# A change to a kernel

A Trainium2 kernel in raw Bass. Each change is traced through the code before it is run; then its result is given, and at the end why.

## The inputs

From the reference program:

~~~python
kernel_name = 'mk_flamingo_gated_d2_seqx_r8_ba0e2f'
~~~

The reference program's inputs, by name, type and shape:

~~~text
x: float32 [8, 56, 128]
ctx_1024: float32 [8, 1500, 128]
g_xattn: float32 [2]
g_ffn: float32 [2]
L0_ffn_w_q: float32 [128, 1024]
L0_ffn_keys: float32 [8, 32, 2, 64]
L0_ffn_w_down: float32 [8192, 128]
L0_ffn_w_up: float32 [8192, 128]
L1_xattn_Wq: float32 [128, 128]
L1_xattn_bq: float32 [128]
L1_xattn_Wk: float32 [128, 128]
L1_xattn_bk: float32 [128]
L1_xattn_Wv: float32 [128, 128]
L1_xattn_bv: float32 [128]
L1_xattn_Wo: float32 [128, 128]
L1_xattn_bo: float32 [128]
L1_ffn_W_router: float32 [128, 8]
L1_ffn_b_router: float32 [8]
L1_ffn_W1: float32 [8, 128, 512]
L1_ffn_b1: float32 [8, 512]
L1_ffn_W2: float32 [8, 512, 128]
L1_ffn_b2: float32 [8, 128]
~~~

## The kernel

This version passes the check below. Parts that the changes do not touch are left out, as marked.

~~~python
from contextlib import ExitStack
import concourse.bass as bass
from concourse import mybir
ALU = mybir.AluOpType
ACT = mybir.ActivationFunctionType
AX_X = mybir.AxisListType.X
F32 = mybir.dt.float32
BF16 = mybir.dt.bfloat16
F16 = mybir.dt.float16
I32 = mybir.dt.int32
U32 = mybir.dt.uint32
P = 128
BIG = 1.0e20
EPS = 1.0e-5
def view(ap, dims, offset=0):
    return bass.AP(tensor=ap.tensor, offset=ap.offset + offset, ap=[list(ap.ap[0])] + dims)
def build_gated_layers(nc, x_T, ctx_T, ctx_nat, g_xattn, g_ffn, weights, fold_w, w_tab, W1, W2, out):
    NB, NJ, D = out.shape
    NI = ctx_T.shape[1] // NB
    TOK = NB * NJ
    LB = P // NB
    C = 100
    NS = NI // C
    assert NS * C == NI and NS < LB and D == P
    BS = LB * (NJ + NS - 2)
    assert NI <= 2048
    STEPS = NJ + NS - 1
    PADJ = NS - 1
    JW = NJ + PADJ
    SLOT = C + 1
    OFF = float(NS * SLOT + 1)
    NEVER = 4096.0
    assert 2 * LB * SLOT - OFF <= 2048
    PIECE = 500
    NPIECE = NI // PIECE
    SPP = PIECE // C
    PAIRS = NB // 2
    UN = NPIECE * PAIRS
    J64 = P // 2
    SQ_RING, D_RING = 3, 3
    TB = 5
    NTB = STEPS // TB
    assert NTB * TB == STEPS
    KRING = 4
    STORES = 8
    FIRST_VALUE_HOP = 6
    DT_STEPS = PIECE // C
    NHK, NK = 8, 32
    FOLD = fold_w.shape[1] // 3 * 2
    NH = 16
    DH = D // NH
    HQ = NH * NJ
    NCH = -(-NI // P)
    VT, VTW = NH // 2, 2 * DH + 1
    VW = VT * VTW
    UNITS = NH // 2 * NPIECE
    PRODUCTS = ((0, 0), (1, 0), (2, 0), (0, 2), (0, 1), (1, 1))
    NPR = len(PRODUCTS) * 2 * DH
    KPIECE = 375
    KPB = NI // KPIECE
    NKP = NB * KPB
    KBANKS = (4, 5, 6, 7)
    KEYS_OF_CHUNK = [0, 1] + 7 * [3] + 5 * [2]
    KEY_STEPS = [range(sum(KEYS_OF_CHUNK[:k]), sum(KEYS_OF_CHUNK[:k + 1])) for k in range(NTB)]
    assert KPIECE * KPB == NI and KRING == len(KBANKS) and NKP == sum(KEYS_OF_CHUNK)
    MAXROW_AT = 10
    LEAD = 4
    DUE = [min(3 * (g + 1), 2 * (g + 1) + LEAD, (NB - 1) * UNITS) for g in range(NB * NCH)]
    assert all(DUE[b * NCH + MAXROW_AT - 1] >= (b + 1) * UNITS for b in range(NB - 1))
    NE, F = W1.shape[0], W1.shape[2]
    FC = F // P
    TT = TOK // 4
    CUT = 3 * TT
    LN_COLS = ((0, TOK),) + 3 * ((0, CUT), (CUT, TOK))
    LN_BANK = (0, 0, 7, 0, 3, 0, 3)
    PAIR_COLS = ((0, 2 * NJ), (2 * NJ, TOK))
    CODES = [(k * TB, TB) for k in range(NTB - 1)] + [(STEPS - TB, TB - 1), (STEPS - 1, 1)]
    NCODES = len(CODES)
    TILES = (range(3), range(3, 4))
    assert CUT % NJ == 0
    with ExitStack() as ctx:
        def sb(name, shape, dt=F32):
            return ctx.enter_context(nc.sbuf_tensor(name, shape, dt))
        def sem(name):
            return ctx.enter_context(nc.semaphore(name))
        banks = ctx.enter_context(nc.psum_tensor("banks", [P, 8, 512], F32))
        ps = [banks[:, i, :] for i in range(8)]
        ctxT = sb("ctxT", [P, NB * NI])
        N_DIST, N_NAT, N_JUMP, N_R = NB * BS + P, 4 * NS * D, NJ * C, (STEPS + 1) * SLOT
# ... lines 90 to 93 left out
        work = sb("work", [P, 10 * TB * C + TB * SLOT])
        N_B = TB * C
        NVALS = NCH * NB * VW + 32
# ... lines 97 to 99 left out
        KQW = -(-3 * KPIECE // 2)
# ... lines 101 to 105 left out
        NW = NS * D
# ... lines 107 to 110 left out
        nat = [arena[0:C, o:o + NW] for o in (o_n0, o_n1, o_n1 + NW)] + \
            [ctxT[0:C, i * NW:(i + 1) * NW] for i in range(NB - 3)]
        assert 8 * N_B + KQW <= 10 * N_B
        R = arena[:, o_R:]
        mring = work[:, 0:2 * N_B]
        dts = work[:, 2 * N_B:4 * N_B]
        rise = [work[:, (4 + a) * N_B:(5 + a) * N_B] for a in range(2)]
        left = [work[:, 6 * N_B + a * N_B // 2:6 * N_B + (a + 1) * N_B // 2].bitcast(F16) for a in range(2)]
        rises = work[:, 7 * N_B:7 * N_B + N_B // 2].bitcast(F16)
        o_nv = 8 * N_B + KQW
        never = [w.bitcast(F16) for w in (work[:, 7 * N_B + N_B // 2:8 * N_B], work[:, o_nv:o_nv + N_B // 2])]
        assert o_nv + N_B // 2 <= 10 * N_B
        gate = work[:, 10 * N_B:]
        taken = 0
        def later(rows, n, dt=F32):
            nonlocal taken
            words = n if dt == F32 else -(-n // 2)
            ap = work[0:rows, taken:taken + words]
            taken += words
            assert taken <= 10 * N_B + TB * SLOT
            return ap if dt == F32 else ap.bitcast(dt)
        steps16 = sb("steps16", [P, TB * SLOT], F16)
        o_sd = SQ_RING * 2 * PIECE
        o_xm = o_sd + D_RING * PIECE
# ... lines 135 to 137 left out
        xn2 = jump[:, o_xm + NB * J64:o_xm + 2 * NB * J64].rearrange("p (b j) -> p b j", b=NB)
        assert o_xm + 2 * NB * J64 <= N_JUMP
        bbc = sb("bbc", [P, PAIRS])
        ident = sb("ident", [P, P])
        wts = sb("wts", [P, weights.shape[1]])
        at = 0
        def weight(n):
            nonlocal at
            at += n
            return wts[:, at - n:at]
# ... lines 148 to 150 left out
        bvAB, Wr, b1s, b2s, brB = weight(2), weight(W1.shape[0]), weight(NE * F // P), weight(NE), weight(NE)[0:TT, :]
        assert at == weights.shape[1]
        key_parts = nc.dram_tensor("key_parts", (NB, 3, P, NI), BF16, kind="Internal").ap()
        G = 2 * DH
        meanw = sb("meanw", [P, P])
        ones = sb("ones", [P, P])
        blk = sb("blk", [P, P])
        first = sb("first", [P, NB])
        pidx = sb("pidx", [P, 1], I32)
        lane_i = sb("lane_i", [P, 1], I32)
        lane = sb("lane", [P, 1])
        twice = sb("twice", [P, SLOT * 2])
        one16 = sb("one16", [P, P], F16)
        never16 = sb("never16", [P, P], F16)
        minusb = sb("minusb", [P, P], BF16)
        rowc2 = sb("rowc2", [C, NS])
        rowc21 = sb("rowc21", [C, NS])
        acc = sb("acc", [P, STEPS], F16)
        blk16 = sb("blk16", [P, P], F16)
        e_last = sb("e_last", [P, 1])
        ZW = STEPS + 1
        zt = mring[:, 0:NB * ZW].rearrange("p (b j) -> p b j", b=NB)
        hit_at = mring[:, NB * ZW:NB * ZW + 2 * SLOT]
        EB = work[0:C, 6 * N_B:6 * N_B + NB * ZW].rearrange("c (b j) -> c b j", b=NB)
        assert NB * ZW + 2 * SLOT <= 2 * N_B and NB * ZW <= 2 * N_B
        Pm = R[0:C, 0:2 * NS * 2 * NJ].rearrange("c (r s n) -> c r s n", r=2, s=NS)
        U = work[:, 8 * N_B:8 * N_B + NB // 2 * D].rearrange("p (t d) -> p t d", d=D)
        o_am = 8 * N_B + NB // 2 * D
        A_RING = 6
        Am = work[0:C, o_am:o_am + A_RING * 2 * NJ].rearrange("c (a n) -> c a n", a=A_RING)
        g4 = sb("g4", [P, 4])
        gt = sb("gt", [P, 4])
        x_tok = sb("x_tok", [TT, 4, D])
        xT = sb("xT", [P, TOK])
        xc = sb("xc", [P, TOK])
        xsq = sb("xsq", [P, TOK])
        rstd = sb("rstd", [P, TOK])
        xnT = sb("xnT", [P, TOK])
        epsc = sb("epsc", [P, 1])
        pad0 = sb("pad0", [P, 1])
        warm = sb("warm", [P, 1])
        left_last = sb("left_last", [P, C], F16)
        SUM_BANK = (6, 7, 5, 4)
        foldw = arena[:, o_fold:o_fold + FOLD + FOLD // 2]
# ... lines 195 to 209 left out
        KPW = NH // 2 * NI // 2
        kp_words = [ctxT[:, 0:KPW], ctxT[:, KPW:2 * KPW], arena[:, o_kp:o_kp + KPW]]
        KP = [w.bitcast(BF16).rearrange("p (m i) -> p m i", m=NH // 2) for w in kp_words]
        assert o_kp + 4 * NHK * 2 * D <= o_R + N_R and KPW <= 4 * NHK * 2 * D
        QP = arena[:, o_att + 2 * HQ:o_att + 6 * HQ].bitcast(BF16).rearrange(
            "p (m b n) -> p m b n", m=NH // 2, b=NB)
        Qm = Pt.rearrange("p r n -> p (r n)")[:, 0:2 * TOK]
        hm = sb("hm", [P, 2])
        QS = later(P, 3 * 2 * TOK, BF16).rearrange("p (x n) -> p x n", x=3)
# ... lines 219 to 223 left out
        both = arena[:, o_att + 6 * HQ:o_att + 6 * HQ + 8 * NJ]
        assert o_att + 6 * HQ + 8 * NJ <= N_DIST + N_NAT + N_JUMP + N_R
        o_pick = o_att + 6 * HQ + 8 * NJ
        picks = arena[:, o_pick:o_pick + NH // 2 * 3 * NPR // 2].bitcast(BF16).rearrange(
            "p (m x n) -> p m x n", m=NH // 2, x=3)
        assert o_pick + NH // 2 * 3 * NPR // 2 == o_kp
        masked = later(P, 8 * NJ)
        num = masked[:, 0:4 * NJ].rearrange("p (i a q) -> p i a q", i=2, a=2)
        OAB = QS.rearrange("p x n -> p (x n)").bitcast(F32)[:, 0:2 * TOK].rearrange("p (a n) -> p a n", a=2)
# ... lines 233 to 286 left out
        s_eb = sem("hops_spread")
        s_ebc = sem("hops_spread_copied")
        s_ex = sem("rows_summed")
        s_u = sem("sums_copied")
        s_uT = sem("sums_transposed")
        s_gate = sem("gates_ready")
        s_natfree = sem("nat_used")
        s_out = sem("out_stored")
        s_tabs = sem("attention_tables_step")
        s_lane32 = sem("row_of_quarter_ready")
        s_et = sem("expert_tables_step")
        s_kx = [sem(f"key_part_rounded{x}") for x in range(3)]
        s_kr = [sem(f"key_part_taken_off{x}") for x in range(2)]
        s_kd = [sem(f"key_parts_stored{r}") for r in range(STORES)]
        s_kpl = [[sem(f"key_parts_loaded{r}_{half}") for half in range(2)] for r in range(3)]
        s_am = sem("path_starts_ready")
        s_pm = sem("path_masks_ready")
        s_qs = sem("queries_split")
        s_ql = sem("query_parts_laid")
        s_qpa = sem("query_parts_copied_by_act")
        s_qpv = sem("query_parts_copied_by_dve")
        s_picks = sem("row_picks_ready")
        s_one = sem("ones_rows_ready")
        s_wqT = sem("memory_query_weights_loaded")
        s_vz = sem("value_tiles_filled")
        s_fold = sem("keys_folded")
        s_fold_sb = sem("folded_keys_copied")
        s_xr = sem("hidden_state_updated")
# ... lines 315 to 361 left out
        def piece(a, u):
            n, g = u // PAIRS, u % PAIRS
            return a.rearrange("p (b i) -> p b i", b=NB)[:, 2 * g:2 * g + 2, n * PIECE:(n + 1) * PIECE]
        def rises_of(k):
            o = N_B - C if k == NCODES - 1 else 0
            return rises[:, o:o + CODES[k][1] * C]
        def left_of(k):
            return left_last[:, :] if k == NCODES - 1 else left[k % 2][:, 0:CODES[k][1] * C]
# ... lines 370 to 372 left out
        def _(sp):
# ... lines 374 to 377 left out
            def store_keys(n):
                sp.wait_ge(s_kx[2], n + 1)
                i = n % KPB * KPIECE
                sp.dma_start(key_parts[n // KPB, :, :, i:i + KPIECE].rearrange("x p i -> p x i"),
                             kq[n % STORES]).then_inc(s_kd[n % STORES], 16)
# ... lines 383 to 394 left out
            def load_key_parts(b):
                for c, (kx, _) in enumerate(PRODUCTS):
                    if b < 2 and c >= 2:
                        sp.wait_ge(s_kpl[b][c % 2], 16 * (c // 2))
                    sp.dma_start(KP[b % 3][c:NPR:len(PRODUCTS), :, :],
                                 key_parts[b, kx].rearrange("(m r) i -> r m i", r=2 * DH)
                                 ).then_inc(s_kpl[b % 3][c % 2], 16)
            for r in range(STORES):
                sp.wait_ge(s_kd[r], 16 * len(range(r, NKP, STORES)))
            sp.wait_ge(s_ex, NB // 2)
            for b in range(2):
                load_key_parts(b)
# ... lines 407 to 419 left out
        def _(pool):
            n = 0
            def done(ins):
                nonlocal n
                n += 1
                ins.then_inc(s_pool, 1)
# ... lines 426 to 474 left out
            for t in range(4):
                pool.wait_ge(s_idx, t + 1)
                for h in range(NHK):
                    c = t * NHK + h
                    nc.gpsimd.indirect_dma_start(
                        out=gath[:, t, h, :], out_offset=None, in_=w_tab[:, :],
                        in_offset=bass.IndirectOffsetOnAxis(ap=idx[:, c:c + 1], axis=0)).then_inc(s_gath[t], 16)
            pool.wait_ge(s_t, 10)
            pool.wait_ge(s_ex, NB // 2)
            nc.gpsimd.memset(ctxT[NPR:P, 0:2 * KPW], 1.0 + 0x3F80 / 2.0 ** 23).then_inc(s_one, 1)
            pool.wait_ge(s_otok, 4)
# ... lines 486 to 497 left out
            def step(ins):
                nonlocal steps
                steps += 1
                ins.then_inc(s_nst, 1)
                pool.wait_ge(s_nst, steps)
# ... lines 503 to 520 left out
        def _(act):
# ... lines 522 to 525 left out
            def squares(u):
                act.wait_ge(s_ctx[u], 16)
                if u >= SQ_RING:
                    act.wait_ge(s_dot, u - SQ_RING + 1)
                nc.scalar.activation(sqT[:, u % SQ_RING, :, :], piece(ctxT, u), ACT.Square).then_inc(s_sq, 1)
            def dist_of(u):
                n, g = u // PAIRS, u % PAIRS
                act.wait_ge(s_turn, u + 1)
                nc.scalar.activation(view(dist[:, :], [[JW, SPP], [BS, 2], [1, NJ]], 2 * g * BS + n * SPP * JW + PADJ),
                                     view(ps[2 + 4 * (u % 2)][0:C, :], [[P, SPP], [J64, 2], [1, NJ]]), ACT.Sqrt
                                     ).then_inc(s_dist, 1)
            squares(0)
            act.wait_ge(s_mw, 1)
            for i, (lo, hi) in enumerate(PAIR_COLS):
                act.wait_ge(s_var, i + 1)
                nc.scalar.activation(rstd[:, lo:hi], ps[i][:, lo:hi], ACT.Sqrt, bias=epsc[:, 0:1]).then_inc(s_std, 1)
            squares(1)
            squares(2)
            def lane_distances(q):
                act.wait_ge(s_dt, q + 1)
                if q >= 2:
                    act.wait_ge(s_scan, DT_STEPS * (q - 1))
                nc.scalar.activation(dts[:, (q % 2) * PIECE:(q % 2 + 1) * PIECE], ps[q % 2][:, 0:PIECE],
                                     ACT.Copy).then_inc(s_dtc, 1)
            def key_step(n):
                if n < NKP:
# ... lines 552 to 554 left out
                    nc.scalar.activation(kq[n % STORES][:, 0, :], ps[KBANKS[n % KRING]][:, 0:KPIECE], ACT.Identity,
                                         bias=cols[:, 1:2]).then_inc(s_kx[0], 1)
                for x in (1, 2):
                    m = n - x
                    if 0 <= m < NKP:
                        act.wait_ge(s_kr[x - 1], m + 1)
                        nc.scalar.activation(kq[m % STORES][:, x, :], ps[KBANKS[m % KRING]][:, 0:KPIECE], ACT.Identity,
                                             bias=cols[:, 1:2]).then_inc(s_kx[x], 1)
            def rise_signs(k):
                act.wait_ge(s_rise, k + 1)
                if k >= 1:
                    act.wait_ge(s_nv, min(k, NTB - 1))
                nc.scalar.activation(rises_of(k), rise[k % 2][:, 0:CODES[k][1] * C], ACT.Sign).then_inc(s_sgn, 1)
            for u in range(UN):
                if u % PAIRS == 1 and u > 1:
                    lane_distances(u // PAIRS - 1)
                dist_of(u)
# ... lines 572 to 593 left out
            for n in range(NCH // 4 * NB):
                b, i = n // (NCH // 4), n % (NCH // 4)
                act.wait_ge(s_vp, n + 1)
                tail = NI - (NCH - 1) * P if i == NCH // 4 - 1 else P
                for r, c0, c1 in ((P, 0, 4),) if tail == P else ((P, 0, 3), (tail, 3, 4)):
                    dst = vals[0:r, (b * NCH + 4 * i + c0) * VW:(b * NCH + 4 * i + c1) * VW].rearrange(
                        "p (c g w) -> p c g w", g=VT, w=VTW)
                    last = nc.scalar.activation(
                        dst[:, :, :, 0:2 * DH],
                        ps[4 + n % 4][0:r, c0 * D:c1 * D].rearrange("p (c g w) -> p c g w", g=VT, w=2 * DH),
                        ACT.Copy)
                last.then_inc(s_vc, 1)
            def path_starts(g):
                for s in range(NS):
                    i = g * NS + s
                    if i >= A_RING:
                        act.wait_ge(s_pm, i - A_RING + 1)
                    nc.scalar.activation(Am[:, i % A_RING, :].rearrange("c (b j) -> c b j", j=NJ),
                                         EB[:, 2 * g:2 * g + 2, s:s + NJ], ACT.Relu, scale=-1.0,
                                         bias=rowc21[:, s:s + 1]).then_inc(s_am, 1)
            def path_sums(g):
                act.wait_ge(s_ex, g + 1)
                for par in range(2):
                    nc.scalar.activation(U[64 * par:64 * par + NJ, g, :], ps[SUM_BANK[g]][64 * par:64 * par + NJ, 0:D],
                                         ACT.Copy).then_inc(s_u, 1)
            act.wait_ge(s_ebc, 2)
            path_starts(0)
            act.wait_ge(s_fold, 1)
            nc.scalar.activation(fold[:, :], ps[3], ACT.Copy).then_inc(s_fold_sb, 1)
            for g in range(1, NB // 2):
                path_starts(g)
            for g in range(NB // 2):
                path_sums(g)
            def deviation(k):
                lo, hi = LN_COLS[k]
                act.wait_ge(s_var, k + 2)
                nc.scalar.activation(rstd[:, lo:hi], ps[LN_BANK[k]][:, lo:hi], ACT.Sqrt, bias=epsc[:, 0:1]
                                     ).then_inc(s_std, 1)
            for part, tiles in enumerate(TILES):
                deviation(1 + part)
                act.wait_ge(s_xnk, part + 1)
                t0, t1 = tiles[0], tiles[-1] + 1
                nc.scalar.activation(x_tok[:, t0:t1, :], ps[4 + part][0:TT, t0 * D:t1 * D].rearrange(
                    "p (t d) -> p t d", d=D), ACT.Copy).then_inc(s_xnc, 1)
            def gelu(t):
                act.wait_ge(s_hcol, t + 1)
                nc.scalar.activation(hcol[:, t, :], hcol[:, t, :], ACT.Gelu).then_inc(s_gelu, 1)
# ... lines 641 to 644 left out
            def maxima_rows(b):
                act.wait_ge(s_nmt, b + 1)
                nc.scalar.activation(QP[NPR:NPR + 3, :, b, :], maxrows[b % 2], ACT.Copy).then_inc(s_nmc, 1)
            def head_sums(b):
                act.wait_ge(s_pv, NCH * (b + 1))
                if b >= 1:
                    act.wait_ge(s_ob, b)
                nc.scalar.activation(Osb.rearrange("p a m q -> p (a m q)"), ps[6 + b % 2][:, 0:4 * NJ], ACT.Copy
                                     ).then_inc(s_oc, 1)
            def denominators(b):
                act.wait_ge(s_den, b + 1)
                nc.scalar.activation(both[:, 4 * NJ:8 * NJ], ps[6 + b % 2][:, 256:256 + 4 * NJ], ACT.Copy
                                     ).then_inc(s_dnc, 1)
            def query_rows(half, m, bank):
                act.wait_ge(s_ql, half * NH // 2 + m + 1)
                nc.scalar.activation(QP[0:NPR, m, half * NB // 2:(half + 1) * NB // 2, :],
                                     ps[bank][0:NPR, 0:TOK].rearrange("p (b n) -> p b n", n=2 * NJ), ACT.Copy
                                     ).then_inc(s_qpa, 1)
# ... lines 663 to 667 left out
            for b in range(NB):
                for c in range(NCH):
                    if c == 4 and b >= 1:
                        denominators(b - 1)
                    g = b * NCH + c
                    rows = min(P, NI - c * P)
                    act.wait_ge(s_s2, g + 1)
                    if g >= 2:
                        act.wait_ge(s_pv, g - 1)
                    nc.scalar.activation(
                        Pt[0:rows, g % 2, :].rearrange("p (a n) -> p a n", a=2),
                        banks[0:rows, 2 + 2 * (g % 2):4 + 2 * (g % 2), 0:HQ // 2], ACT.Exp,
                        scale=float(DH) ** -0.5).then_inc(s_exp, 1)
                    if c == 1 and b >= 1:
                        head_sums(b - 1)
# ... lines 683 to 687 left out
            def hidden(i):
                act.wait_ge(s_h, i + 1)
                if i >= 4:
                    act.wait_ge(s_yu, i - 3)
                nc.scalar.activation(hT[:, i % 4, :], ps[5 + i % 2][:, 0:TOK], ACT.Relu, bias=b1s[:, i:i + 1]
                                     ).then_inc(s_hc, 1)
            hidden(0)
# ... lines 695 to 715 left out
        def _(ve):
            n = 0
            def link(ins):
                nonlocal n
                n += 1
                ins.then_inc(s_dve, 1)
                ve.wait_ge(s_dve, n)
# ... lines 723 to 726 left out
            nc.vector.memset(xn2, 0.0).then_inc(s_xmz, 1)
            nc.vector.memset(e_last[:, :], 2.0 * (NS * SLOT - 1) - OFF)
            nc.vector.memset(view(dist[:, :], [[BS, NB], [JW, NS], [1, PADJ]]), BIG)
            nc.vector.memset(view(dist[:, :], [[BS, NB], [1, BS - NS * JW + 1]], NS * JW - 1), BIG)
            nc.vector.memset(dist[:, NB * BS:NB * BS + P], BIG)
            for i, (lo, hi) in enumerate(PAIR_COLS):
                ve.wait_ge(s_mean, i + 1)
                link(nc.vector.tensor_tensor(xc[:, lo:hi], xT[:, lo:hi], ps[i][:, lo:hi], ALU.subtract))
                nc.vector.tensor_tensor(xsq[:, lo:hi], xc[:, lo:hi], xc[:, lo:hi], ALU.mult).then_inc(s_cen, 1)
            link(nc.vector.memset(gate[:, :], 0.0))
            nc.vector.memset(pad0[:, :], 0.0).then_inc(s_const, 1)
            ve.wait_ge(s_pool, 6)
            link(nc.vector.tensor_scalar(lane_i[:, :], pidx[:, :], LB - 1, None, ALU.bitwise_and))
            nc.vector.tensor_scalar(rowc21[:, :], rowc2[:, :], 1.0, None, ALU.add)
            link(nc.vector.tensor_copy(lane[:, :], lane_i[:, :]))
            link(nc.vector.tensor_scalar(lane_i[:, :], pidx[:, :], 31, None, ALU.bitwise_and))
            nc.vector.tensor_copy(l32[:, :], lane_i[:, :]).then_inc(s_lane32, 1)
            ve.wait_ge(s_lane32, 1)
            link(nc.vector.tensor_scalar(lane_i[:, :], pidx[:, :], DH, None, ALU.bitwise_and))
            link(nc.vector.tensor_copy(hm[:, 0:1], lane_i[:, :]))
            link(nc.vector.tensor_scalar(hm[:, 1:2], hm[:, 0:1], 0.0, None, ALU.is_gt))
            link(nc.vector.tensor_scalar(hm[:, 0:1], hm[:, 1:2], 0.0, None, ALU.is_equal))
            nc.vector.memset(view(gate[:, :], [[SLOT, TB], [1, 1]]), -2.0 * NEVER)
            link(nc.vector.memset(R[:, 0:SLOT], BIG))
            link(nc.vector.tensor_scalar(R[:, 0:1], lane[:, :], 0.0, BIG, ALU.is_gt, ALU.mult))
            link(nc.vector.scalar_tensor_tensor(out=twice[:, :], in0=lane[:, 0:1].broadcast_to([P, 2 * SLOT]),
                                                scalar=2.0 * SLOT, in1=twice[:, :], op0=ALU.mult, op1=ALU.add))
            def centre(k):
                lo, hi = LN_COLS[k]
                ve.wait_ge(s_mean, k + 2)
                link(nc.vector.tensor_tensor(xc[:, lo:hi], xT[:, lo:hi], ps[LN_BANK[k]][:, lo:hi], ALU.subtract))
                nc.vector.tensor_tensor(xsq[:, lo:hi], xc[:, lo:hi], xc[:, lo:hi], ALU.mult).then_inc(s_cen, 1)
            def scale(k):
                lo, hi = LN_COLS[k]
                ve.wait_ge(s_std, k + 2)
                link(nc.vector.reciprocal(rstd[:, lo:hi], rstd[:, lo:hi]))
                nc.vector.tensor_tensor(xnT[:, lo:hi], xc[:, lo:hi], rstd[:, lo:hi], ALU.mult).then_inc(s_xn, 1)
            ve.wait_ge(s_xmz, 1)
            xn_b = xnT[:, :].rearrange("p (b j) -> p b j", j=NJ)
            for i, (lo, hi) in enumerate(PAIR_COLS):
# ... lines 767 to 769 left out
                link(nc.vector.tensor_tensor(xnT[:, lo:hi], xc[:, lo:hi], rstd[:, lo:hi], ALU.mult))
                nc.vector.tensor_scalar(xm2[:, b0:b1, 0:NJ], xn_b[:, b0:b1, :], -2.0, None, ALU.mult
                                        ).then_inc(s_xm, 1)
            nc.vector.tensor_tensor(xn2[:, :, 0:NJ], xn_b, xn_b, ALU.mult).then_inc(s_cen, 1)
            nc.vector.tensor_scalar(steps16[:, :].rearrange("p (t c) -> p t c", c=SLOT),
                                    view(twice[:, :], [[0, TB], [2, SLOT]]), -1.0, None, ALU.add
                                    ).then_inc(s_const, 1)
            ve.wait_ge(s_const, 3)
            ve.wait_ge(s_pool, 9)
            nc.vector.tensor_copy(one16[:, :], ident[:, :])
            nc.vector.tensor_scalar(minusb[:, :], ident[:, :], -1.0, None, ALU.mult)
            nc.vector.tensor_scalar(never16[:, :], ident[:, :], -NEVER, None, ALU.mult)
            nc.vector.tensor_copy(blk16[:, :], blk[:, :]).then_inc(s_blk, 1)
            ve.wait_ge(s_bb, 1)
            nc.vector.tensor_copy(bbc[:, :], ps[7][:, 0:PAIRS]).then_inc(s_bbe, 1)
            ve.wait_ge(s_bbe, 1)
            def d2_of(u):
                ve.wait_ge(s_dot, u + 1)
                if u >= D_RING:
                    ve.wait_ge(s_turn, u - D_RING + 1)
                g = u % PAIRS
                nc.vector.tensor_scalar(sd[:, u % D_RING, :], ps[4 + u % 2][:, 0:PIECE], bbc[:, g:g + 1], 0.0,
                                        ALU.add, ALU.max).then_inc(s_d2, 1)
# ... lines 793 to 795 left out
                def add_alignment(part):
                    t0, t1 = TILES[part][0], TILES[part][-1] + 1
                    ve.wait_ge(s_uT, part + 1)
                    x4 = xT[:, :].rearrange("p (t a j) -> p t a j", a=2, j=NJ)[:, t0:t1, :, :]
                    nc.vector.scalar_tensor_tensor(
                        out=x4, in0=ps[(3, 6)[part]][:, :].rearrange("p (t a j) -> p t a j", a=2, j=64)[
                            :, t0:t1, :, 0:NJ], scalar=gt[:, 0:1], in1=x4, op0=ALU.mult, op1=ALU.add
                        ).then_inc(s_xr, 1)
                    ve.wait_ge(s_xr, part + 1)
# ... lines 805 to 837 left out
                def down(t):
                    ve.wait_ge(s_gath[t], 16 * NHK)
                    link(nc.vector.tensor_tensor(pr, gath[:, t, :, 0:D], x_tok[:, t, :].unsqueeze(1).broadcast_to(
                        [TT, NHK, D]), ALU.mult))
                    nc.vector.tensor_reduce(hcol[:, t, :], pr, AX_X, ALU.add).then_inc(s_hcol, 1)
                    ve.wait_ge(s_hcol, t + 1)
                def up(t):
                    ve.wait_ge(s_gelu, t + 1)
                    link(nc.vector.tensor_tensor(hcol[:, t, :], hcol[:, t, :], score[:, t, :], ALU.mult))
                    link(nc.vector.tensor_tensor(pr, gath[:, t, :, D:], hcol[:, t, :].unsqueeze(2).broadcast_to(
                        [TT, NHK, D]), ALU.mult))
                    nc.vector.tensor_reduce(x_tok[:, t, :], view(prod[0:TT, :], [[1, D], [D, NHK]]), AX_X, ALU.add
                                            ).then_inc(s_otok, 1)
                    ve.wait_ge(s_otok, t + 1)
                def add_memory(part):
                    lo, hi = LN_COLS[3 + part]
                    ve.wait_ge(s_oT, part + 1)
                    nc.vector.scalar_tensor_tensor(out=xT[:, lo:hi], in0=ps[(1, 6)[part]][:, lo:hi], scalar=gt[:, 2:3],
                                                   in1=xT[:, lo:hi], op0=ALU.mult, op1=ALU.add).then_inc(s_xr, 1)
                    ve.wait_ge(s_xr, 3 + part)
# ... lines 858 to 868 left out
            def attention_layer():
# ... lines 870 to 878 left out
                ve.wait_ge(s_qs, 2)
                nc.vector.tensor_tensor(QS[:, 2, :], Qm, QS[:, 1, :], ALU.subtract).then_inc(s_qs, 1)
                for m in range(1, NH // 2, 2):
                    ve.wait_ge(s_ql, m + 1)
                    nc.vector.tensor_copy(QP[0:NPR, m, 0:NB // 2, :], ps[m][0:NPR, 0:TOK].rearrange(
                        "p (b n) -> p b n", n=2 * NJ)).then_inc(s_qpv, 1)
                def reduce_scores(b, u):
                    k = b * UNITS + u
                    ve.wait_ge(s_s1, k + 1)
                    nc.vector.tensor_reduce(mx3[:, b % 2, u // NPIECE, u % NPIECE:u % NPIECE + 1],
                                            ps[k % (6 if b == 0 else 2)][0:2 * NJ, 0:PIECE], AX_X, ALU.max
                                            ).then_inc(s_mx, 1)
# ... lines 891 to 907 left out
                def invert(b):
                    ve.wait_ge(s_ndm, b + 1)
                    nc.vector.reciprocal(nd[:, 1, :], nd[:, 1, :]).then_inc(s_rcp, 1)
# ... lines 911 to 932 left out
                def chained(ins):
                    nonlocal n
                    n += 1
                    ins.then_inc(s_dve, 1)
# ... lines 937 to 950 left out
                def add_attention(part):
                    lo, hi = LN_COLS[5 + part]
                    ve.wait_ge(s_wo, part + 1)
                    link(nc.vector.tensor_scalar(xc[:, lo:hi], ps[1][:, lo:hi], cols[:, 2:3], None, ALU.add))
                    nc.vector.scalar_tensor_tensor(out=xT[:, lo:hi], in0=xc[:, lo:hi], scalar=gt[:, 1:2],
                                                   in1=xT[:, lo:hi], op0=ALU.mult, op1=ALU.add).then_inc(s_xr, 1)
                    ve.wait_ge(s_xr, 5 + part)
# ... lines 958 to 969 left out
            def expert_layer():
# ... lines 971 to 976 left out
                for i in range(2):
# ... lines 978 to 982 left out
                    if i == 0:
                        link(nc.vector.scalar_tensor_tensor(out=lg[:, 0, :], in0=lg[:, 1, :], scalar=-3.0e38,
                                                            in1=lg[:, 0, :], op0=ALU.mult, op1=ALU.add))
                nc.vector.tensor_tensor(rs[:, 4, :], rs[:, 1, :], rs[:, 0, :], ALU.subtract).then_inc(s_lgd, 1)
                ve.wait_ge(s_lge, 1)
                link(nc.vector.tensor_scalar(rs[:, 6, :], rs[:, 5, :], 1.0, None, ALU.add))
# ... lines 989 to 1015 left out
            def jump_inputs(k):
                t, n = CODES[k]
                nc.vector.tensor_tensor(three(left_of(k)), R_slot(t, n, 1, C), R_slot(t, n, 0, C), ALU.is_lt)
                nc.vector.tensor_tensor(three(rise[k % 2][:, 0:n * C]), R_slot(t + 1, n, 0, C),
                                        three(mring[:, t % (2 * TB) * C:(t % (2 * TB) + n) * C]), ALU.subtract
                                        ).then_inc(s_rise, 1)
            def rows_not_left(k):
                n = CODES[k][1]
                ve.wait_ge(s_sgn, k + 1)
                nc.vector.tensor_tensor(never[k % 2][:, 0:n * C], rises_of(k), left_of(k), ALU.is_lt
                                        ).then_inc(s_nv, 1)
            def jump_targets(k):
                t, n = CODES[k]
                ve.wait_ge(s_code, k + 1)
                nc.vector.tensor_tensor_scan(where[:, t * SLOT:(t + n) * SLOT], gate[:, 0:n * SLOT],
                                             ps[3 - k % 2][:, 0:n * SLOT], 0.0, ALU.add, ALU.max).then_inc(s_carry, 1)
            D2_AT = {1: (6,), 3: (7,), 5: (8, 9), 7: (10,), 8: (11,)}
            for t in range(STEPS):
# ... lines 1034 to 1036 left out
                if t >= 1:
                    ve.wait_ge(s_scan, t)
                nc.vector.tensor_tensor(m, R_slot(t, 1, 1, C), R_slot(t, 1, 0, C), ALU.min)
                link(nc.vector.stream_shuffle(R_slot(t + 1, 1, 0, 1), R_slot(t, 1, C, 1), shift))
                if t % DT_STEPS == 0:
                    ve.wait_ge(s_dtc, t // DT_STEPS + 1)
                d = dts[:, (t % (2 * DT_STEPS)) * C:(t % (2 * DT_STEPS) + 1) * C]
                nc.vector.tensor_tensor_scan(view(R, [[1, C]], (t + 1) * SLOT + 1), m, d,
                                             R[:, (t + 1) * SLOT:(t + 1) * SLOT + 1], ALU.min, ALU.add
                                             ).then_inc(s_scan, 1)
                if t % TB == 0 and t >= 2 * TB:
                    rows_not_left(t // TB - 2)
                if t % TB == 1 and t >= TB:
                    jump_inputs(t // TB - 1)
                if t == STEPS - 2:
# ... lines 1052 to 1054 left out
                    jump_inputs(NTB - 1)
                if t % TB == 4 and t >= 2 * TB:
                    jump_targets(t // TB - 2)
            ve.wait_ge(s_scan, STEPS)
# ... lines 1059 to 1063 left out
            jump_targets(NTB)
            nc.vector.tensor_scalar(zt[:, :, 0:1], first[:, :].unsqueeze(2), -OFF, None, ALU.mult)
            ve.wait_ge(s_carry, NCODES)
            for t in range(STEPS - 1, 0, -1):
# ... lines 1068 to 1070 left out
                nc.vector.scalar_tensor_tensor(
                    out=hit_at.rearrange("p (c k) -> p c k", k=2),
                    in0=twice[:, :].rearrange("p (c k) -> p c k", k=2), scalar=e,
                    in1=view(where, [[1, SLOT], [0, 2]], t * SLOT),
                    op0=ALU.is_equal, op1=ALU.mult, accum_out=acc[:, t - 1:t]).then_inc(s_hit, 1)
            ve.wait_ge(s_hop, STEPS - 1)
            nc.vector.tensor_tensor(
                zt[:, :, 1:STEPS], ps[2][:, 0:STEPS - 1].unsqueeze(1).broadcast_to([P, NB, STEPS - 1]),
                first[:, :].unsqueeze(2).broadcast_to([P, NB, STEPS - 1]), ALU.mult)
            nc.vector.tensor_scalar(zt[:, :, STEPS:ZW], first[:, :].unsqueeze(2), 2.0 * (NS * SLOT - 1) - OFF, None,
                                    ALU.mult).then_inc(s_z, 1)
            nc.vector.memset(U, 0.0)
            ve.wait_ge(s_eb, 1)
            for half in range(2):
                b0, b1 = half * NB // 2, (half + 1) * NB // 2
                nc.vector.tensor_copy(EB[:, b0:b1, :], ps[half][0:C, 0:NB // 2 * ZW].rearrange(
                    "c (b j) -> c b j", b=NB // 2)).then_inc(s_ebc, 1)
            ve.wait_ge(s_ebc, 2)
            for i in range(NB // 2 * NS):
                g, s = i // NS, i % NS
                if s == 0 and g >= 2:
                    ve.wait_ge(s_ex, g - 1)
                ve.wait_ge(s_am, i + 1)
                nc.vector.scalar_tensor_tensor(
                    out=Pm[:, g % 2, s, :].rearrange("c (b j) -> c b j", j=NJ),
                    in0=EB[:, 2 * g:2 * g + 2, s + 1:s + 1 + NJ], scalar=rowc2[:, s:s + 1],
                    in1=Am[:, i % A_RING, :].rearrange("c (b j) -> c b j", j=NJ), op0=ALU.is_ge, op1=ALU.min
                    ).then_inc(s_pm, 1)
            ve.wait_ge(s_gate, 1)
            memory_layer()
            attention_layer()
            expert_layer()
        @block.tensor
        def _(pe):
            def mean_of(k):
                lo, hi = LN_COLS[k]
                nc.tensor.matmul(ps[LN_BANK[k]][:, lo:hi], meanw[:, :], xT[:, lo:hi], start=True, stop=True
                                 ).then_inc(s_mean, 1)
            def variance_of(k):
                lo, hi = LN_COLS[k]
                pe.wait_ge(s_cen, k + 3)
                nc.tensor.matmul(ps[LN_BANK[k]][:, lo:hi], meanw[:, :], xsq[:, lo:hi], start=True, stop=True
                                 ).then_inc(s_var, 1)
# ... lines 1114 to 1129 left out
            def turn(u):
                pe.wait_ge(s_d2, u + 1)
                if u >= 2:
                    pe.wait_ge(s_dist, u - 1)
                for s in range(SPP):
                    last = nc.tensor.transpose(view(ps[2 + 4 * (u % 2)][0:C, :], [[1, P]], s * P),
                                               sd[:, u % D_RING, s * C:(s + 1) * C], ident[:, :])
                last.then_inc(s_turn, 1)
# ... lines 1138 to 1152 left out
            def lane_columns(q):
                if q >= 2:
                    pe.wait_ge(s_dtc, q - 1)
                for i in range(DT_STEPS):
                    t = q * DT_STEPS + i
                    src = view(dist[:, :], [[JW - 1, P]], t + PADJ)
                    last = nc.tensor.transpose(ps[q % 2][:, i * C:(i + 1) * C], src, ident[0:C, 0:C])
                last.then_inc(s_dt, 1)
            def keys_of(n):
                if n >= KRING:
                    pe.wait_ge(s_kx[2], n - KRING + 1)
                nc.tensor.matmul(ps[KBANKS[n % KRING]][:, 0:KPIECE], Wk_sb[:, :],
                                 ctxT[:, n * KPIECE:(n + 1) * KPIECE], start=True, stop=False,
                                 skip_group_check=True).then_inc(s_kp, 1)
            def take_off(n, x):
                pe.wait_ge(s_kx[x], n + 1)
                nc.tensor.matmul(ps[KBANKS[n % KRING]][:, 0:KPIECE], minusb[:, :], kq[n % STORES][:, x, :],
                                 start=False, stop=(x == 1), skip_group_check=True).then_inc(s_kr[x], 1)
            def key_step(n):
                if n + 1 < NKP:
                    keys_of(n + 1)
                if n < NKP:
                    take_off(n, 0)
                if n >= 1:
                    take_off(n - 1, 1)
            def jump_codes(k):
                pe.wait_ge(s_nv, k + 1)
                if k >= 2:
                    pe.wait_ge(s_carry, k - 1)
                bank, n = ps[3 - k % 2], CODES[k][1]
                inner = view(bank, [[SLOT, n], [1, C]], 1)
                nc.tensor.matmul(bank[:, 0:n * SLOT], one16[:, :], steps16[:, 0:n * SLOT], start=True, stop=False,
                                 skip_group_check=True)
                nc.tensor.matmul(inner, one16[:, :], left_of(k), start=False, stop=False,
                                 skip_group_check=True)
                nc.tensor.matmul(inner, never16[:, :], never[k % 2][:, 0:n * C], start=False, stop=True,
                                 skip_group_check=True).then_inc(s_code, 1)
# ... lines 1190 to 1213 left out
            def value(i):
                n, k = i // 4, i % 4
                b, c = i // NCH, i % NCH
                if k == 0 and n >= 4:
                    pe.wait_ge(s_vc, n - 3)
                rows = min(P, NI - c * P)
                last = nc.tensor.matmul(ps[4 + n % 4][0:rows, k * D:(k + 1) * D],
                                        ctxT[:, b * NI + c * P:b * NI + c * P + rows], Wv_sb, start=True, stop=True)
                if k == 3:
                    last.then_inc(s_vp, 1)
            values = 0
            for h in range(STEPS - 1):
# ... lines 1226 to 1234 left out
                values = due
            assert values == NB * NCH
            pe.wait_ge(s_z, 1)
            for half in range(2):
                last = nc.tensor.matmul(ps[half][0:C, 0:NB // 2 * ZW], ones[:, 0:C],
                                        zt[:, half * NB // 2:(half + 1) * NB // 2, :].rearrange("p b j -> p (b j)"),
                                        start=True, stop=True)
            last.then_inc(s_eb, 1)
            pe.wait_ge(s_wqT, 16)
            for c in range(8):
                last = nc.tensor.matmul(ps[3][:, c * 2 * NK:(c + 1) * 2 * NK], wqT[:, c * P:(c + 1) * P],
                                        keyT[:, c * 2 * NK:(c + 1) * 2 * NK], start=True, stop=True)
            last.then_inc(s_fold, 1)
            pe.wait_ge(s_vc, NCH // 4 * NB)
            def sums(g, slabs):
                if slabs[0] == 0:
                    pe.wait_ge(s_pm, NS * (g + 1))
                    pe.wait_ge(s_nat2[2 * g], 16)
                    pe.wait_ge(s_nat2[2 * g + 1], 16)
                for s in slabs:
                    for par in range(2):
                        b = 2 * g + par
                        last = nc.tensor.matmul(ps[SUM_BANK[g]][64 * par:64 * par + NJ, 0:D],
                                                Pm[:, g % 2, s, par * NJ:(par + 1) * NJ],
                                                nat[b][:, s * D:(s + 1) * D],
                                                start=(s == 0), stop=(s == NS - 1), skip_group_check=True)
                if slabs[-1] == NS - 1:
                    last.then_inc(s_ex, 1)
            def sums_transposed(part):
                pe.wait_ge(s_u, 2 * (TILES[part][-1] + 1))
                for t in TILES[part]:
                    last = nc.tensor.transpose(ps[(3, 6)[part]][:, t * P:(t + 1) * P], U[:, t, :], ident[:, :])
                last.then_inc(s_uT, 1)
            def tokens(part):
                pe.wait_ge(s_xn, 1 + part)
                for t in TILES[part]:
                    nc.tensor.matmul(ps[t][0:TT, :], xnT[:, t * TT:(t + 1) * TT], fold[:, :],
                                     start=True, stop=True).then_inc(s_sim, 1)
                for t in TILES[part]:
                    last = nc.tensor.transpose(ps[4 + part][0:TT, t * D:(t + 1) * D], xnT[:, t * TT:(t + 1) * TT],
                                               ident[:, :])
                last.then_inc(s_xnk, 1)
            sums(0, range(NS))
            sums(1, range(NS))
            sums(2, range(NS))
            sums(3, range(NS // 2))
            pe.wait_ge(s_fold_sb, 1)
            sums_transposed(0)
            sums(3, range(NS // 2, NS))
            pe.wait_ge(s_xr, 1)
            mean_of(1)
# ... lines 1286 to 1307 left out
            def query_rows(half, m, bank):
                n0 = half * TOK
                for x in range(3):
                    last = nc.tensor.matmul(ps[bank][0:NPR, 0:TOK], picks[:, m, x, :], QS[:, x, n0:n0 + TOK],
                                            start=(x == 0), stop=(x == 2))
                last.then_inc(s_ql, 1)
# ... lines 1314 to 1321 left out
            def project_output(part):
                lo, hi = LN_COLS[5 + part]
                pe.wait_ge(s_ob, hi // NJ)
                for half in range(2):
                    last = nc.tensor.matmul(ps[1][:, lo:hi], WoAB[:, half, :], OAB[:, half, lo:hi],
                                            start=(half == 0), stop=(half == 1))
                last.then_inc(s_wo, 1)
# ... lines 1329 to 1342 left out
            def maxima_to_rows(b):
                pe.wait_ge(s_np, b + 1)
                if b >= 2:
                    pe.wait_ge(s_ob, b - 1)
                for pair in range(NH // 2):
                    last = nc.tensor.transpose(maxrows[b % 2][:, pair, :], npart[:, pair, :],
                                               identb[0:2 * NJ, 0:2 * NJ])
                last.then_inc(s_nmt, 1)
# ... lines 1351 to 1423 left out
            def hidden(i):
                e, c = i // FC, i % FC
                if i >= 2:
                    pe.wait_ge(s_hc, i - 1)
                nc.tensor.matmul(ps[5 + i % 2][:, 0:TOK], W1s[:, e, c * P:(c + 1) * P], xnT[:, :],
                                 start=True, stop=True).then_inc(s_h, 1)
            def output(i):
                e, c = i // FC, i % FC
                pe.wait_ge(s_hc, i + 1)
                if c == 0 and e >= 2:
                    pe.wait_ge(s_yc, e - 1)
                nc.tensor.matmul(ps[7 if e % 2 else 0][:, 0:TOK], W2s[:, i, :], hT[:, i % 4, :],
                                     start=(c == 0), stop=(c == FC - 1)).then_inc(s_yu, 1)
# ... lines 1437 to 1462 left out
_INS = ["x_T", "ctx_T", "ctx_nat", "g_xattn", "g_ffn", "weights", "fold_w", "w_tab", "L1_ffn_W1", "L1_ffn_W2"]
def laid_weights(inputs, np):
    v = lambda name: np.asarray(inputs["L1_" + name], np.float32)
    WoAB, bvAB = np.zeros((P, 2, P), np.float32), np.zeros((P, 2), np.float32)
    Wo, bv = v("xattn_Wo").reshape(2, 4, 16, P), v("xattn_bv").reshape(2, 4, 16)
    for half in range(2):
        for q in range(4):
            WoAB[32 * q:32 * q + 16, half], bvAB[32 * q:32 * q + 16, half] = Wo[half, q], bv[half, q]
    NE = v("ffn_b2").shape[0]
    return np.concatenate([
        v("xattn_Wk"), np.stack([v("xattn_bq"), v("xattn_bk"), v("xattn_bo")], axis=1), v("xattn_Wq"), v("xattn_Wv"),
        WoAB.reshape(P, -1), bvAB, v("ffn_W_router"), v("ffn_b1").reshape(NE, -1, P).transpose(2, 0, 1).reshape(P, -1),
        v("ffn_b2").T, np.tile(v("ffn_b_router"), (P, 1))], axis=1)
def laid_fold(inputs, np):
    keys = np.asarray(inputs["L0_ffn_keys"], np.float32)
    kt = np.zeros((2, 64, 2, 4, 2, 32), np.float32)
    for a in range(2):
        kt[a, :, :, :, a, :] = keys.reshape(4, 2, 32, 2, 64)[:, a].transpose(3, 2, 0, 1)
    wq = np.asarray(inputs["L0_ffn_w_q"]).reshape(P, -1, P).transpose(2, 1, 0)
    return np.concatenate([wq.reshape(P, -1), kt.reshape(P, -1)], axis=1)
def kernel(**inputs):
# ... lines 1484 to 1496 left out
    for name in _INS:
        a = np.ascontiguousarray(laid[name])
        arrays[f"in_{name}"] = a
        args.append(nc.dram_tensor(f"in_{name}", a.shape, mybir.dt.from_np(a.dtype), kind="ExternalInput").ap())
    shape = np.asarray(inputs["x"]).shape
    args.append(nc.dram_tensor("out_x", shape, mybir.dt.float32, kind="ExternalOutput").ap())
# ... lines 1503 to 1506 left out
~~~

## The check

Each version is built for the chip and then run in the instruction-level simulator with its race detector on. The run must end, and the outputs must be finite and agree with the reference within bounds. A version can fail by a data race, a semaphore race, a deadlock, NaN or inf, wrong values, a read of memory that it has not written, or a refusal by the build. The simulator fills memory that was never written with NaN and refuses most reads of bytes that still belong to an earlier tile.

## Change 1, to the kernel above

~~~diff
--- before.py
+++ after.py
@@ -164,20 +164,23 @@
         never16 = sb("never16", [P, P], F16)
         minusb = sb("minusb", [P, P], BF16)
         rowc2 = sb("rowc2", [C, NS])
-        rowc21 = sb("rowc21", [C, NS])
+        rows16 = sb("rows16", [C, NS], F16)
         acc = sb("acc", [P, STEPS], F16)
         blk16 = sb("blk16", [P, P], F16)
         e_last = sb("e_last", [P, 1])
         ZW = STEPS + 1
         zt = mring[:, 0:NB * ZW].rearrange("p (b j) -> p b j", b=NB)
         hit_at = mring[:, NB * ZW:NB * ZW + 2 * SLOT]
-        EB = work[0:C, 6 * N_B:6 * N_B + NB * ZW].rearrange("c (b j) -> c b j", b=NB)
+        EB = work[0:C, 6 * N_B:6 * N_B + NB * ZW // 2].bitcast(F16).rearrange("c (b j) -> c b j", b=NB)
         assert NB * ZW + 2 * SLOT <= 2 * N_B and NB * ZW <= 2 * N_B
+        EDGES = NJ + 1
+        above = [work[0:C, (2 + 2 * r) * N_B:(2 + 2 * r) * N_B + EDGES * NS].bitcast(F16).rearrange(
+            "c (b n) -> c b n", b=2) for r in range(2)]
+        assert EDGES * NS <= 2 * N_B
         Pm = R[0:C, 0:2 * NS * 2 * NJ].rearrange("c (r s n) -> c r s n", r=2, s=NS)
         U = work[:, 8 * N_B:8 * N_B + NB // 2 * D].rearrange("p (t d) -> p t d", d=D)
         o_am = 8 * N_B + NB // 2 * D
-        A_RING = 6
-        Am = work[0:C, o_am:o_am + A_RING * 2 * NJ].rearrange("c (a n) -> c a n", a=A_RING)
+        begun = work[0:C, o_am:o_am + NJ * NS].bitcast(F16).rearrange("c (b n) -> c b n", b=2)
         g4 = sb("g4", [P, 4])
         gt = sb("gt", [P, 4])
         x_tok = sb("x_tok", [TT, 4, D])
@@ -299,7 +302,8 @@
         s_kr = [sem(f"key_part_taken_off{x}") for x in range(2)]
         s_kd = [sem(f"key_parts_stored{r}") for r in range(STORES)]
         s_kpl = [[sem(f"key_parts_loaded{r}_{half}") for half in range(2)] for r in range(3)]
-        s_am = sem("path_starts_ready")
+        s_above = sem("edges_less_rows_ready")
+        s_begun = sem("edges_not_above_ready")
         s_pm = sem("path_masks_ready")
         s_qs = sem("queries_split")
         s_ql = sem("query_parts_laid")
@@ -603,25 +607,13 @@
                         ps[4 + n % 4][0:r, c0 * D:c1 * D].rearrange("p (c g w) -> p c g w", g=VT, w=2 * DH),
                         ACT.Copy)
                 last.then_inc(s_vc, 1)
-            def path_starts(g):
-                for s in range(NS):
-                    i = g * NS + s
-                    if i >= A_RING:
-                        act.wait_ge(s_pm, i - A_RING + 1)
-                    nc.scalar.activation(Am[:, i % A_RING, :].rearrange("c (b j) -> c b j", j=NJ),
-                                         EB[:, 2 * g:2 * g + 2, s:s + NJ], ACT.Relu, scale=-1.0,
-                                         bias=rowc21[:, s:s + 1]).then_inc(s_am, 1)
             def path_sums(g):
                 act.wait_ge(s_ex, g + 1)
                 for par in range(2):
                     nc.scalar.activation(U[64 * par:64 * par + NJ, g, :], ps[SUM_BANK[g]][64 * par:64 * par + NJ, 0:D],
                                          ACT.Copy).then_inc(s_u, 1)
-            act.wait_ge(s_ebc, 2)
-            path_starts(0)
             act.wait_ge(s_fold, 1)
             nc.scalar.activation(fold[:, :], ps[3], ACT.Copy).then_inc(s_fold_sb, 1)
-            for g in range(1, NB // 2):
-                path_starts(g)
             for g in range(NB // 2):
                 path_sums(g)
             def deviation(k):
@@ -737,7 +729,7 @@
             nc.vector.memset(pad0[:, :], 0.0).then_inc(s_const, 1)
             ve.wait_ge(s_pool, 6)
             link(nc.vector.tensor_scalar(lane_i[:, :], pidx[:, :], LB - 1, None, ALU.bitwise_and))
-            nc.vector.tensor_scalar(rowc21[:, :], rowc2[:, :], 1.0, None, ALU.add)
+            nc.vector.tensor_copy(rows16[:, :], rowc2[:, :])
             link(nc.vector.tensor_copy(lane[:, :], lane_i[:, :]))
             link(nc.vector.tensor_scalar(lane_i[:, :], pidx[:, :], 31, None, ALU.bitwise_and))
             nc.vector.tensor_copy(l32[:, :], lane_i[:, :]).then_inc(s_lane32, 1)
@@ -1080,22 +1072,39 @@
             nc.vector.tensor_scalar(zt[:, :, STEPS:ZW], first[:, :].unsqueeze(2), 2.0 * (NS * SLOT - 1) - OFF, None,
                                     ALU.mult).then_inc(s_z, 1)
             nc.vector.memset(U, 0.0)
+            def edges_less_rows(g):
+                ve.wait_ge(s_ebc, g // 2 + 1)
+                nc.vector.tensor_tensor(
+                    above[g % 2].rearrange("c b (x s) -> c b x s", s=NS),
+                    bass.AP(tensor=EB.tensor, offset=EB.offset + 2 * g * ZW,
+                            ap=[EB.ap[0], [ZW, 2], [1, EDGES], [1, NS]]),
+                    rows16[:, :].unsqueeze(1).unsqueeze(1).broadcast_to([C, 2, EDGES, NS]), ALU.subtract
+                    ).then_inc(s_above, 1)
+            def edges_not_above(g):
+                ve.wait_ge(s_above, g + 1)
+                nc.vector.tensor_scalar(begun, above[g % 2][:, :, 0:NJ * NS], 0.0, None, ALU.is_le
+                                        ).then_inc(s_begun, 1)
+            def path_masks(g):
+                ve.wait_ge(s_begun, g + 1)
+                if g >= 2:
+                    ve.wait_ge(s_ex, g - 1)
+                for par in range(2):
+                    nc.vector.scalar_tensor_tensor(
+                        out=Pm[:, g % 2, :, par * NJ:(par + 1) * NJ].rearrange("c s x -> c x s"),
+                        in0=above[g % 2][:, par, NS:].rearrange("c (x s) -> c x s", s=NS), scalar=0.0,
+                        in1=begun[:, par, :].rearrange("c (x s) -> c x s", s=NS), op0=ALU.is_ge, op1=ALU.mult
+                        ).then_inc(s_pm, 1)
             ve.wait_ge(s_eb, 1)
             for half in range(2):
                 b0, b1 = half * NB // 2, (half + 1) * NB // 2
                 nc.vector.tensor_copy(EB[:, b0:b1, :], ps[half][0:C, 0:NB // 2 * ZW].rearrange(
                     "c (b j) -> c b j", b=NB // 2)).then_inc(s_ebc, 1)
-            ve.wait_ge(s_ebc, 2)
-            for i in range(NB // 2 * NS):
-                g, s = i // NS, i % NS
-                if s == 0 and g >= 2:
-                    ve.wait_ge(s_ex, g - 1)
-                ve.wait_ge(s_am, i + 1)
-                nc.vector.scalar_tensor_tensor(
-                    out=Pm[:, g % 2, s, :].rearrange("c (b j) -> c b j", j=NJ),
-                    in0=EB[:, 2 * g:2 * g + 2, s + 1:s + 1 + NJ], scalar=rowc2[:, s:s + 1],
-                    in1=Am[:, i % A_RING, :].rearrange("c (b j) -> c b j", j=NJ), op0=ALU.is_ge, op1=ALU.min
-                    ).then_inc(s_pm, 1)
+            edges_less_rows(0)
+            for g in range(NB // 2):
+                edges_not_above(g)
+                if g + 1 < NB // 2:
+                    edges_less_rows(g + 1)
+                path_masks(g)
             ve.wait_ge(s_gate, 1)
             memory_layer()
             attention_layer()
@@ -1248,7 +1257,7 @@
             pe.wait_ge(s_vc, NCH // 4 * NB)
             def sums(g, slabs):
                 if slabs[0] == 0:
-                    pe.wait_ge(s_pm, NS * (g + 1))
+                    pe.wait_ge(s_pm, 2 * (g + 1))
                     pe.wait_ge(s_nat2[2 * g], 16)
                     pe.wait_ge(s_nat2[2 * g + 1], 16)
                 for s in slabs:
~~~

### Trace

1. Hunks in order.
 - Allocation: `rowc21` (fp32) goes, `rows16` (F16) comes. `EB` becomes F16. `above[0..1]` are new at `work` words 2*N_B and 4*N_B. `Am` becomes `begun` (F16) at `o_am`.
 - Semaphores: `s_am` goes, `s_above` and `s_begun` come.
 - ACT: `path_starts` and `act.wait_ge(s_ebc, 2)` go.
 - DVE setup: the `rowc21` add becomes `tensor_copy(rows16, rowc2)`.
 - DVE paths: 60 mask instructions become `edges_less_rows`, `edges_not_above` and two `path_masks` instructions per g.
 - PE: `s_pm` threshold goes from NS*(g+1) to 2*(g+1).

2. Sizes. `SUM_BANK` has four entries, so NB=8 and LB=16. PIECE=500 and KPIECE=375 both divide NI, and NS<16, so NI=1500 and NS=15. `NKP` = 32 agrees with sum(KEYS_OF_CHUNK) = 0+1+21+10 = 32. Fourteen chunks fit STEPS=70, NJ=56, ZW=71 and N_B=500. TT=112, TOK=448.

3. Bytes in `work`, in words:
 - `zt` is 0..568 and `hit_at` 568..770.
 - `above[0]` is 1000..1855, `above[1]` 2000..2855 (57*15=855 words, 1710 halves, 2 by 855).
 - `EB` is 3000..3284.
 - `U` is 4000..4512, `begun` 4512..5352.
 `work` ends at 5505, so `begun` stays inside, though it lies over `never[1]` (4563..4813) and part of `gate` (5000..). None of the live ones overlap each other.

4. Are former users of those words finished?
 - `above[0]` covers `dts`: ACT wrote it under `s_dtc`, which DVE waited for, and the last reader is a scan, closed by `ve.wait_ge(s_scan, STEPS)`.
 - `above[1]` covers `rise`, read by ACT's Sign. Code 14 needs `jump_codes(14)`, which needs `s_nv` 15, which `rows_not_left` gives only after `s_sgn` 15. `ve.wait_ge(s_carry, NCODES)` then implies all Sign reads are done.
 - `EB` covers `left`, and `begun` covers `never[1]` and `gate`. PE's reads of the first two precede `s_code`, on which `jump_targets` waits; `gate` is read by those same scans.
 - Words 4512..4563 are the tail of a `kq` slot if one lies at 8*N_B. `memset(U, 0.0)` by the same DVE covers that slot's first words earlier, so whatever orders that store orders `begun`.

5. Could a buffer made with `later` be written while `above` lives? `QS` and `masked` belong to attention, after `memory_layer`. Gathers follow `s_idx`, in the memory layer. Reloads by SP and Pool shown wait for `s_ex` at NB//2=4, which PE posts after `s_pm` 8, the last mask. The place of `fold` is in left-out lines. ACT now writes it after `s_fold` alone; if it lay in `work`, this could matter. That cannot be settled here.

6. Operand shapes. The `EB` view is `[ZW,2],[1,57],[1,15]` from 2*g*71. For g=3 the largest index is 426+71+56+14=567, the last element of 568. Its partition step and offset are taken from the bitcast `EB` itself, in halves. The `rows16` broadcast is [100,2,57,15] with steps 0,0,1. Three free dimensions fit the three 3-D patterns that the Trainium skill's page on DVE scalar operands names for this layout. `above[..][:, par, NS:]` has 840 elements = 56*15, as `begun[:, par, :]` has; the `Pm` output is viewed as x,s of 56 by 15. All operands are SBUF and start at partition 0, so no two inputs start in different quadrants.

7. Values. Does F16 lose a code? OFF=15*101+1=1516. The end code is 2*1514-1516=1512, the start is -1516, and the kernel asserts 2*LB*SLOT-OFF=1716<=2048. Integers in that range are exact in F16, and `steps16` and `acc` already hold such codes in F16. The definition of `rowc2` is left out; as a row code compared with `EB` it lies in the same range. A difference up to about 3000 may round when stored, but its sign and zero survive. The old mask was min(next>=row, relu(row+1-cur)); for integers that is next>=row and cur<=row. The new one is (above[x+1,s]>=0)*(above[x,s]<=0), with above[x+1,s]=EB[x+1+s]-row. They agree.

8. First reads. `rows16` is copied after `ve.wait_ge(s_pool, 6)`, as `rowc21` was, and DVE executes strictly FIFO with many linked instructions after it. `EB` for g=0,1 needs batches 0..3, `s_ebc`>=1; g=2,3 wait for 2. `g // 2 + 1` gives 1,1,2,2. `above` is read after `s_above` g+1, `begun` after `s_begun` g+1. Each of the new read-after-write pairs has a wait on the producer's own increment; by the Trainium skill's VectorE page the DRAIN does not make such a pair safe.

9. Rings. Order: less(0); not(0), less(1), masks(0); not(1), less(2), masks(1); not(2), less(3), masks(2); not(3), masks(3). less(2) rewrites `above[0]` after masks(0); not(1) rewrites `begun` straight after masks(0) reads it, with only an already met `s_above` 2 between. Is that a race? Both sit on one VectorE queue, which the Trainium skill calls strict FIFO, with the next op starting after the former's pipe empties; the hazard it measures is stale reading, not an overwrite of a running reader's input. A later instruction's first write trails its own reads, so the earlier reads are past. How the detector treats such a pair is not stated, which leaves some risk.

10. `Pm` and PE. masks(g) rewrites slot g%2 after `s_ex` g-1: g=2 waits 1, g=3 waits 2, the sums that read that slot. `s_pm` reaches 2,4,6,8; PE waits 2,4,6,8 and reads both parities. The two `path_masks` writes are disjoint columns.

11. Waits removed with ACT's block. `fold` copy needs only `s_fold`, posted by PE after both `EB` matmuls. `path_sums` writes `U` after `s_ex`, which follows `s_pm`, which follows DVE's `memset(U)`. No remaining printed wait names `s_am`. For deadlock: DVE at g=2 waits for sums(0), which needs `s_pm` 2, `nat` and `s_vc`; ACT gives `s_vc` without waiting on the paths. No cycle.

12. PSUM. `EB` copies read banks 0 and 1 after `s_eb`; PE's fold writes bank 3, the sums banks 4 to 7 after `s_vc`. PE's writes to banks 0 to 2 in `tokens` come after `s_xn`, beyond the paths. No new bank pair appears.

13. Weighing: no fault follows from the printed lines. The riskiest new access is the rewrite of `begun` and `above` on DVE behind their readers, closed by queue order; next is the reuse of `dts` and `rise`, closed by `ve.wait_ge(s_scan, STEPS)` and `ve.wait_ge(s_carry, NCODES)`. The place of `fold` remains open. The forecast is a pass.

Verdict before the run: it passes the check (chance of passing: 82 in 100).

### Result

The version failed with a data race.

~~~text
RaceCondition: Single-core race (core 0)
WRITE(work) without proper synchronization with prior op READ(work) which is DVE instruction #402, but this WRITE is only synchronized with DVE instructions through #401.
Prior Instruction I-2127 : DVE TensorScalarPtr wait:S[edges_not_above_ready]>=1 out=[dt.float32@arena_set+22240:[[29411, 100], [1, 56], [112, 15]]] in=[dt.float16@work_set+2015:[[11010, 100], [1, 840]], 0, dt.float16@work_set+9024:[[11010, 100], [1, 840]]] op0=AluOpType.is_ge reverse0=False op1=AluOpType.mult reverse1=False apply_transpose=False is_tensor_scalar_addr=False is_scalar_tensor_tensor=True is_tensor_tensor_scan=False negate_second_output=False  update:S[path_masks_ready]++1
Current Instruction I-2130 : DVE TensorScalarPtr wait:S[edges_less_rows_ready]>=2 out=[dt.float16@work_set+9024:[[11010, 100], [1, 1680]]] in=[dt.float16@work_set+4000:[[11010, 100], [855, 2], [1, 840]], 0] op0=AluOpType.is_le reverse0=False op1=AluOpType.bypass reverse1=False apply_transpose=False is_tensor_scalar_addr=False is_scalar_tensor_tensor=False is_tensor_tensor_scan=False negate_second_output=False  update:S[edges_not_above_ready]++1
~~~

## Trying a fix

The prior instruction I-2127, DVE #402, is the `par` 0 instruction of `path_masks(0)`: half 2015 is `above[0]` at 2000 plus NS=15, and half 9024 is `begun`. The current I-2130 is `edges_not_above(1)`, which rewrites all 1680 halves of `begun`. Its wait `s_above` >= 2 covers only `edges_less_rows(1)`, #401; queue order is not accepted for the masks behind it. The change made `begun` one buffer reused for every g without waiting for its readers. A repair needs `s_pm` >= 2*g before that write, which counts both `par` instructions. Placed in `edges_not_above`, it also covers the same slip in the next `edges_less_rows(g + 1)`: `above[(g + 1) % 2]` was last read by `path_masks(g - 1)`, counted by 2*g.

~~~diff
--- before.py
+++ after.py
@@ -1083,4 +1083,6 @@
             def edges_not_above(g):
                 ve.wait_ge(s_above, g + 1)
+                if g >= 1:
+                    ve.wait_ge(s_pm, 2 * g)
                 nc.vector.tensor_scalar(begun, above[g % 2][:, :, 0:NJ * NS], 0.0, None, ALU.is_le
                                         ).then_inc(s_begun, 1)
~~~

For g = 1, 2, 3 the wait asks for 2, 4, 6, exactly the mask increments issued before it, so it cannot deadlock; later increments of `s_pm` are ordered after it. Both rewrites then follow their readers. After the last group, PE's `s_pm` wait for 8 precedes `sums_transposed(0)`, whose `s_uT` DVE awaits. What stays open is the place of `fold` and other left-out users of `work`, a small risk beside a closed fault. Chance of passing: 86 in 100.

The patched version passed the check.

The pass confirms that the added wait orders the rewrite of `begun` behind the masks, and the check found no second fault behind it; the patched version was not run on a chip. The wait cures the fault that the message reports. The ordering of the `above` slots is read from the code, since no run tested it alone. Given up is any overlap of `edges_not_above(g)` with the masks of the group before.

## Why change 1 failed

The rule comes from the message: on VectorE too, a write after a read needs a wait or an explicit drain that covers the reader. Program order on VectorE is not enough for the detector. The replaced `Am` ring had this protection in `act.wait_ge(s_pm, i - A_RING + 1)`, which the change removed with `path_starts`.

Harm on a chip is not settled. A next VectorE instruction that is not held starts before the former's pipe is empty, but no run here shows whether its writes can reach bytes that the former has yet to read.

The trace in hindsight. Step 9 is wrong. It found the pair, "not(1) rewrites `begun` straight after masks(0) reads it", then argued from FIFO order that "the earlier reads are past". That took issue order for completion and left out that a next op which is not held starts earlier. The printed scan loop waits for `s_scan` before each next step on the same engine.

Step 9 also let the `above` slots pass on queue order: before the patch, `edges_less_rows(2)` and `edges_less_rows(3)` had no wait on the masks that last read their slots. Step 11 checked the removed waits for `fold` and `U` but missed the `s_pm` wait that guarded the reuse of `Am`. Step 13 repeats "closed by queue order".

Step 8 says that each new read after a write waits on the producer's own increment. That is false for `rows16`: its `tensor_copy` posts no increment. It is ordered by the wait of the `link` on the DVE instruction issued after it.

To carry over. When a buffer is reused, also where one engine both fills and reads it, check that each rewrite follows a wait or an explicit drain that covers every earlier reader of those bytes. The increment waited for may come from the last reader or from an instruction ordered after it. A wait met by an instruction issued before that reader does not order the pair for this detector.
